# A change to a kernel

A Trainium2 kernel in raw Bass. Each change is traced through the code before it is run; then its result is given, and at the end why.

## The inputs

From the reference program:

~~~python
kernel_name = 'mk_gnn_preln_d1_gnn_r8_851e41'
_drawn_inputs = setup_inputs
def setup_inputs(seed: int=0):
    np.random.seed(seed)
    _w = jnp.asarray
    def _rec_inputs():
        import jax
        import jax.numpy as jnp
        _gk = jax.random.key(seed)
        x = -0.000202 + 1 * jax.random.normal(jax.random.fold_in(_gk, 1), (12500, 128), jnp.float32)
        src = jax.random.randint(jax.random.fold_in(_gk, 2), (200000,), 0, 12500, jnp.int32)
        dst = jnp.minimum((12500 * jax.random.uniform(jax.random.fold_in(_gk, 3), (200000,)) ** 2.0).astype(jnp.int32), 99999)
        _o = jnp.argsort(dst, stable=True)
        src = src[_o]
        dst = dst[_o]
        edge_attr_64 = 0.000155561 + 1.00019 * jax.random.normal(jax.random.fold_in(_gk, 11), (200000, 64), jnp.float32)
        return (x, src, dst, edge_attr_64)
    x, src, dst, edge_attr_64 = _rec_inputs()
    def _L0_gnn_setup():
        import jax, jax.numpy as jnp
        import numpy as np
        N_NODES, N_EDGES = (6250, 75000)
        NODE_DIM, EDGE_DIM = (128, 64)
        H, HD = (4, 32)
        key = jax.random.key(seed)
        k = jax.random.split(key, 6)
        node_features = jax.random.normal(k[0], (N_NODES, NODE_DIM), jnp.float32)
        edge_indices = jax.random.randint(k[1], (2, N_EDGES), 0, N_NODES, jnp.int32)
        edge_features = jax.random.normal(k[2], (N_EDGES, EDGE_DIM), jnp.float32)
        W_node = jax.random.normal(k[3], (H * HD, NODE_DIM), jnp.float32) / np.sqrt(NODE_DIM).astype(np.float32)
        W_edge = jax.random.normal(k[4], (H * HD, EDGE_DIM), jnp.float32) / np.sqrt(EDGE_DIM).astype(np.float32)
        a = jax.random.normal(k[5], (H, 3 * HD), jnp.float32)
        return {'node_features': node_features, 'edge_indices': edge_indices, 'edge_features': edge_features, 'W_node': W_node, 'W_edge': W_edge, 'a': a}
    _L0_gnn_all = _L0_gnn_setup()
    _L0_gnn_in = {k: v for k, v in _L0_gnn_all.items() if k in ('W_node', 'W_edge', 'a')}
    del _L0_gnn_all
    return {'x': x, 'src': src, 'dst': dst, 'edge_attr_64': edge_attr_64, 'L0_gnn_W_node': _L0_gnn_in['W_node'], 'L0_gnn_W_edge': _L0_gnn_in['W_edge'], 'L0_gnn_a': _L0_gnn_in['a']}
def setup_inputs(seed=0):
    import zlib
    import numpy as np
    out = dict(_drawn_inputs(seed))
    spreads = {}
    factors = {}
    for name, (base, spread) in spreads.items():
        noise = np.random.default_rng([zlib.crc32(name.encode()), seed]).standard_normal(out[name].shape)
        drawn = base * np.exp(spread * noise) if base else spread * noise
        out[name] = jnp.asarray(drawn.astype(out[name].dtype))
    for name, factor in factors.items():
        out[name] = (out[name] * factor).astype(out[name].dtype)
    return out
~~~

## The kernel

This version passes the check below. Parts that the changes do not touch are left out, as marked.

~~~python
import concourse.bass as bass
from concourse import mybir
from contextlib import ExitStack
N_NODES, N_EDGES, NODE_DIM, EDGE_DIM = 12500, 200000, 128, 64
HEADS, HD = 4, 32
P = 128
N_BLOCKS = -(-N_NODES // P)
N_TILES = -(-N_EDGES // P)
TB = -(-(N_TILES + N_BLOCKS - 1) // P)
NS = TB * P
GS = 16
NG = NS // GS
RING = 3
HS = HEADS * GS
ROW = NODE_DIM + HEADS
HC = HD + 1
ACC = HEADS * HC
PAD_DST = 1 << 20
NODE_GROUP = 7
N_NODE_GROUPS = N_BLOCKS // NODE_GROUP
EPS = 1e-5
def gat_kernel(nc, x, src, dst, ea, w_node, w_edge, a, out):
    f32, bf16, i32 = mybir.dt.float32, mybir.dt.bfloat16, mybir.dt.int32
    ALU = mybir.AluOpType
    ACT = mybir.ActivationFunctionType
    X = mybir.AxisListType.X
    ds = bass.ds
    table = nc.dram_tensor("node_table", [N_BLOCKS * P, ROW], f32, kind="Internal").ap()
    ctx = ExitStack()
    with ctx:
        def sb(name, shape, dt):
            return ctx.enter_context(nc.sbuf_tensor(name, shape, dt))
        def pb(name, shape, dt=f32):
            return ctx.enter_context(nc.psum_tensor(name, shape, dt))
        def sem(name):
            return ctx.enter_context(nc.semaphore(name))
# ... lines 37 to 44 left out
        eattr_t = sb("eattr_t", [P, 2, 4 * P], f32)
# ... lines 46 to 61 left out
        w_eatt = sb("w_eatt", [P, 2 * HEADS], f32)
# ... lines 63 to 68 left out
        tgt_slot = sb("tgt_slot", [P, 3 * HEADS, GS], bf16)
# ... lines 70 to 78 left out
        rel_r = sb("rel_r", [HS, RING, P], f32)
# ... lines 80 to 99 left out
        def v3(t, cols):
            return t.rearrange("p (a c) -> p a c", c=cols)
# ... lines 102 to 118 left out
        with ExitStack() as stage:
            def ssem(name):
                return stage.enter_context(nc.semaphore(name))
            def ssb(name, shape, dt):
                return stage.enter_context(nc.sbuf_tensor(name, shape, dt))
# ... lines 124 to 138 left out
            with nc.Block() as block:
                @block.sync
                def _(sp):
                    sp.dma_start(v3(i_dst, P), tiles(1)).then_inc(s_ints, 16)
                    sp.dma_start(v3(i_src, P), src.rearrange("(k q p) -> q k p", q=P, p=P)).then_inc(s_ints, 16)
                    sp.dma_start(v3(i_other, P), tiles(0)).then_inc(s_prev, 16)
                    sp.dma_start(wn[:, :], w_node).then_inc(s_w, 16)
                    for j in range(2):
                        sp.dma_start(we2[:, j, :], w_edge).then_inc(s_w, 16)
                    sp.wait_ge(s_amat0, 1)
                    for h in range(HEADS):
                        sp.dma_start(a_mat[h * HD:(h + 1) * HD, h:3 * HEADS:HEADS],
                                     a[h, :].rearrange("(s d) -> d s", s=3),
                                     allow_slow_non_contiguous=True).then_inc(s_a, 16)
                    sp.wait_ge(s_prev_free, 1)
                    sp.dma_start(v3(i_other, P), tiles(2)).then_inc(s_next, 16)
                @block.gpsimd
                def _(pool):
                    pool.memset(ident[:, :], 0.0).then_inc(s_id0, 1)
                    pool.wait_ge(s_id0, 1)
                    pool.affine_select(out=ident[:, :], in_=ident[:, :], compare_op=ALU.not_equal, fill=1.0,
                                       base=0, pattern=[[-1, P]], channel_multiplier=1).then_inc(s_id, 1)
                    for n, (view, pattern, base_, mult) in enumerate((
                            (i_iota, [[1, 2 * P]], 0, 0), (i_iota[:, 0:1], [[1, 1]], 0, 1),
                            (i_iota[:, 0:TB], [[P, TB]], 0, 1), (i_iota[:, 0:TB], [[P, TB]], 0, 0))):
                        if n:
                            pool.wait_ge(s_iota_free, n)
                        pool.iota(view, pattern=pattern, base=base_, channel_multiplier=mult).then_inc(s_iota, 1)
                    pool.wait_ge(s_iota_free, 4)
                    pool.iota(block_s[:, :].bitcast(i32), pattern=[[1, NS]], base=0, channel_multiplier=0).then_inc(s_iota, 1)
                    pool.wait_ge(s_iota_free, 5)
                    pool.iota(v3(block_s[:, :].bitcast(i32), P), pattern=[[P * P, TB], [1, P]], base=0,
                              channel_multiplier=P).then_inc(s_iota, 1)
                @block.vector
                def _(dve):
                    step = [0]
                    def link(ins):
                        step[0] += 1
                        ins.then_inc(s_dve, 1)
                        dve.wait_ge(s_dve, step[0])
                    V = nc.vector
                    V.memset(a_mat[:, :], 0.0).then_inc(s_amat0, 1)
# ... lines 181 to 239 left out
                    for k in range(TB):
# ... lines 241 to 249 left out
                        V.tensor_copy(i_lastkey[0:1, c], bank[3][0:1, P:2 * P])
                        V.tensor_scalar(start_row[:, c], bank[3][0:1, 2 * P:3 * P], float(P), None, ALU.mult).then_inc(s_selfree, 1)
                    dve.wait_ge(s_selfree, 2 * TB)
                    link(V.tensor_scalar(block_1h[:, :], block_s[:, :], pcol[:, 0:1], None, ALU.is_equal))
# ... lines 254 to 271 left out
                def _(pe):
                    T = nc.tensor
                    pe.wait_ge(s_id, 1)
                    pe.wait_ge(s_w, 48)
                    pe.wait_ge(s_a, 16 * HEADS)
                    T.transpose(bank[4][:, 0:P], wn[:, :], ident[:, :])
                    T.matmul(bank[4][:, P:P + 2 * HEADS], wn[:, :], a_mat[:, 0:2 * HEADS], start=True, stop=True)
                    T.matmul(bank[4][:, 2 * P:2 * P + HEADS], we2[:, :, :].rearrange("p a d -> p (a d)"),
                             a_mat[:, 2 * HEADS:], start=True, stop=True).then_inc(s_wt_ps, 1)
                    for n, colsof in enumerate((lambda k: v3(t_b, P)[:, k, P - 1:P], lambda k: cnt[:, k:k + 1])):
                        pe.wait_ge(s_rowsrc, n + 1)
                        for c in range(4):
                            if 4 * n + c:
                                pe.wait_ge(s_rowfree, 4 * n + c)
                            for k in range(4 * c, min(4 * c + 4, TB)):
                                last = T.transpose(bank[0][0:1, (k % 4) * P:(k % 4 + 1) * P], colsof(k), ident[:, :])
                            last.then_inc(s_tp, 1)
                        pe.wait_ge(s_row, n + 1)
                        for k in range(TB):
                            last = T.matmul(bank[1][:, 16 * n + k:16 * n + k + 1], rowscan[0:1, k * P:(k + 1) * P], ones[0:1, 0:1],
                                            start=True, stop=True)
                        last.then_inc(s_colps, 1)
                    def bc(t):
                        return t.broadcast_to((P, P))
                    for k in range(TB):
                        parts = [(k - 1, P), (k, 0)] if k else [(0, 0)]
                        pe.wait_ge(s_sel, k + 1)
                        for half, quantities in enumerate((
                                (lambda i: v3(t_src, P)[:, i, :], lambda i: v3(t_dst, P)[:, i, :],
                                 lambda i: v3(t_a, P)[:, i, :], lambda i: bc(base[:, i:i + 1])),
                                (lambda i: bc(v3(t_dst, P)[:, i, 0:1]), lambda i: bc(v3(t_dst, P)[:, i, P - 1:P]),
                                 lambda i: bc(tile_no[:, i:i + 1])))):
                            if k:
                                pe.wait_ge(s_selfree, 2 * (k - 1) + half + 1)
                            for n, q in enumerate(quantities):
                                for i, off in parts:
                                    last = T.matmul(bank[2 + half][:, n * P:(n + 1) * P], q(i), sel[:, i, off:off + P],
                                                    start=(i == parts[0][0]), stop=(i == k))
                            last.then_inc(s_selps, 1)
        with ExitStack() as stage:
            def ssem(name):
                return stage.enter_context(nc.semaphore(name))
            def ssb(name, shape, dt):
                return stage.enter_context(nc.sbuf_tensor(name, shape, dt))
            W = NODE_GROUP
            WP = NODE_DIM + 2 * HEADS
            WD = W * NODE_DIM
# ... lines 319 to 334 left out
            with nc.Block() as block:
                @block.sync
                def _(sp):
                    def load(g, q):
                        sp.dma_start(xg[:, q, :, :], x_g[g, :, :, :] if isinstance(g, int) else x_g[ds(g, 1), :, :, :].rearrange("g p i d -> (g p) i d")).then_inc(s_x[q], 16)
                    def store(g, q):
                        sp.dma_start(tab_g[g, :, :, :] if isinstance(g, int) else tab_g[ds(g, 1), :, :, :].rearrange("g p i d -> (g p) i d"), rows[:, q, :, :]).then_inc(s_rows[q], 16)
                    load(0, 0)
                    load(1, 1)
                    for g in range(N_NODE_GROUPS):
                        if g + 2 < N_NODE_GROUPS:
                            sp.wait_ge(s["centered"], g + 1)
                            load(g + 2, g % 2)
                        sp.wait_ge(s["rows1"], g + 1)
                        store(g, g % 2)
                    for q in range(2):
                        sp.wait_ge(s_rows[q], 16 * (N_NODE_GROUPS // 2))
                @block.vector
                def _(dve):
                    V = nc.vector
                    V.memset(acc[:, :], 0.0).then_inc(s_acc0, 1)
                    def evacuate(g, q):
                        dve.wait_ge(s["h_ps"], g + 1)
                        if g >= 2:
                            dve.wait_ge(s_rows[q], 16 * (g // 2))
                        for b in range(2):
                            last = V.tensor_copy(rows[:, q, 3 * b:3 * b + 3, :], v3(bank[2 + b][:, 0:3 * WP], WP)[:, :, 0:ROW])
                        last.then_inc(s["rows6"], 1)
                        V.tensor_copy(rows[:, q, 6, :], h_bank(6)[:, 0:ROW]).then_inc(s["rows1"], 1)
                        for b in range(2):
                            V.tensor_copy(tgt[:, g * W + 3 * b:g * W + 3 * b + 3, :], v3(bank[2 + b][:, 0:3 * WP], WP)[:, :, ROW:WP])
                        V.tensor_copy(tgt[:, g * W + 6, :], h_bank(6)[:, ROW:WP]).then_inc(s["tgt"], 1)
                    for g in range(N_NODE_GROUPS):
                        q = g % 2
                        dve.wait_ge(s_x[q], 16 * (g // 2 + 1))
                        V.reduce_sum(st[:, 0, :], xg[:, q, :, :], X).then_inc(s["sum"], 1)
                        dve.wait_ge(s["sum"], g + 1)
                        V.tensor_scalar(st[:, 1, :], st[:, 0, :], 1.0 / NODE_DIM, None, ALU.mult).then_inc(s["mean"], 1)
                        dve.wait_ge(s["mean"], g + 1)
                        V.tensor_tensor(xc[:, :, :], xg[:, q, :, :], bcw(st[:, 1, :]), ALU.subtract).then_inc(s["centered"], 1)
                        dve.wait_ge(s["squared"], g + 1)
                        V.reduce_sum(st[:, 2, :], sq[:, :, :], X).then_inc(s["varsum"], 1)
                        dve.wait_ge(s["varsum"], g + 1)
                        V.tensor_scalar(st[:, 3, :], st[:, 2, :], 1.0 / NODE_DIM, EPS, ALU.mult, ALU.add).then_inc(s["var"], 1)
                        dve.wait_ge(s["std"], g + 1)
                        V.reciprocal(st[:, 5, :], st[:, 4, :]).then_inc(s["rstd"], 1)
                        dve.wait_ge(s["rstd"], g + 1)
                        if g:
                            dve.wait_ge(s["hn_t_ps"], g)
                        V.tensor_tensor(hn[:, :, :], xc[:, :, :], bcw(st[:, 5, :]), ALU.mult).then_inc(s["hn"], 1)
                        if g:
                            evacuate(g - 1, 1 - q)
                    evacuate(N_NODE_GROUPS - 1, (N_NODE_GROUPS - 1) % 2)
                    dve.wait_ge(s["tgt"], N_NODE_GROUPS)
                    n = 0
                    full = tgt[:, :, :].rearrange("p b h -> p (b h)")
                    for i in range(3):
                        part = tgt_parts[:, i, :, :].rearrange("p b h -> p (b h)")
                        V.tensor_copy(part, full).then_inc(s_split, 1)
                        n += 1
                        dve.wait_ge(s_split, n)
                        if i < 2:
                            V.tensor_tensor(tres[:, i, :], full, part, ALU.subtract).then_inc(s_split, 1)
                            n += 1
                            dve.wait_ge(s_split, n)
                            full = tres[:, i, :]
                    dve.wait_ge(s_ttps, 1)
                    V.tensor_copy(tgt_t[0:N_BLOCKS, :, :], ps_oht[0:N_BLOCKS, 0:3 * HEADS, :]).then_inc(s_split, 1)
                @block.scalar
                def _(act):
                    S = nc.scalar
                    for g in range(N_NODE_GROUPS):
                        act.wait_ge(s["centered"], g + 1)
                        if g:
                            act.wait_ge(s["varsum"], g)
                        S.activation(sq[:, :, :], xc[:, :, :], ACT.Square).then_inc(s["squared"], 1)
                        act.wait_ge(s["var"], g + 1)
                        S.activation(st[:, 4, :], st[:, 3, :], ACT.Sqrt).then_inc(s["std"], 1)
                        act.wait_ge(s["hn_t_ps"], g + 1)
                        if g:
                            act.wait_ge(s["h_ps"], g)
                        S.activation(hn_t[:, 0:4 * P], bank[0][:, :], ACT.Relu)
                        S.activation(hn_t[:, 4 * P:], bank[1][:, 0:3 * P], ACT.Relu).then_inc(s["hn_t"], 1)
                @block.tensor
                def _(pe):
                    T = nc.tensor
                    for g in range(N_NODE_GROUPS):
                        pe.wait_ge(s["hn"], g + 1)
                        if g:
                            pe.wait_ge(s["hn_t"], g)
                        for n in range(W):
                            last = T.transpose(bank[n // 4][:, (n % 4) * P:(n % 4 + 1) * P], hn[:, n, :], ident[:, :])
                        last.then_inc(s["hn_t_ps"], 1)
                        pe.wait_ge(s["hn_t"], g + 1)
                        if g:
                            pe.wait_ge(s["tgt"], g)
                        for n in range(W):
                            last = T.matmul(h_bank(n), hn_t[:, n * P:(n + 1) * P], w_proj[:, :], start=True, stop=True)
                        last.then_inc(s["h_ps"], 1)
                    pe.wait_ge(s_split, 5)
                    for c in range(3 * HEADS):
                        last = T.transpose(ps_oht[0:N_BLOCKS, c, :], tgt_parts[:, c // HEADS, :, c % HEADS], ident_b[:, :])
                    last.then_inc(s_ttps, 1)
        E_BANK = bank[0:2]
        EDGE_BANK, ROW_BANK = bank[2], bank[3]
        SUM_BANK = bank[4:6]
        ps_tgt_slot = E_BANK[0][:, 0:3 * HEADS * GS]
        ps_att_r, ps_rel_r = E_BANK[1][0:HS, 0:P], E_BANK[1][0:HS, P:2 * P]
        ps_se_flat = EDGE_BANK[:, 0:HS]
        ps_se = ps_se_flat.rearrange("p (s h) -> p h s", h=HEADS)
        ps_te = EDGE_BANK[:, 64:64 + HS]
        ps_lrow, ps_frow = ROW_BANK[0:1, 0:HS], ROW_BANK[0:1, 64:64 + HS]
        ps_cols = ROW_BANK[0:HS, 128:130]
        ps_drop = ROW_BANK[:, 132:132 + HEADS]
        ps_m = ROW_BANK[:, 192:192 + HS]
        with ExitStack() as stage:
            def ssem(name):
                return stage.enter_context(nc.semaphore(name))
            s_ea = [ssem(f"eattr_loaded{q}") for q in range(RING)]
            s_g = [ssem(f"rows_gathered{q}") for q in range(RING)]
            names = ("idx relg onehot onehot_b oht_ps oht eattr_ps eattr_t0 eattr_t1 tgt_slot_ps tgt_slot se_ps u te_ps z att "
                     "rowsT_ps att_r rel_r same fwd rmax ends_ps thru lmax mfwd fcont mbase mrun cfirst clast drop carry "
                     "cols_ps from_first from_last rm1 mx m_ps arg ex enm alpha_arg alpha scaled lastex vals_h vals sum_ps added "
                     "pool_go pe_go").split()
# ... lines 459 to 461 left out
            def flat(t):
                return t.rearrange("p h s -> p (h s)")
            class Group:
                def __init__(self, k, i=None):
                    self.n = k if i is None else i * RING + k
                    self.uses = k // RING if i is None else i + k // RING
                    self.slot = k % RING
                    self.first = i is None and k == 0
            BATCHES = [list(range(t, min(t + 3, GS))) for t in range(0, GS, 3)]
            ENDS = [b[-1] for b in BATCHES]
            FRONT = RING + 2
            assert (NG - FRONT) % RING == 0
            with nc.Block() as block:
                @block.sync
                def _(sp):
                    def body(g, wait=True):
                        for part in range(GS // 8):
                            _, starts = nc.values_load_multi_w_load_instructions(
                                start_row[0:1, ds(g.n * GS + 8 * part, 8)], engines=[mybir.EngineType.SP], min_val=0,
                                max_val=(N_TILES - 1) * P, skip_runtime_bounds_check_because="tile numbers times 128")
                            if part == 0 and wait:
                                sp.wait_ge(s["eattr_ps"], g.n - (RING - 1))
                            for j in range(8):
                                sp.dma_start(eattr[:, g.slot, 8 * part + j, :], ea[ds(starts[j], P), :]).then_inc(s_ea[g.slot], 16)
                    for k in range(FRONT):
                        body(Group(k), wait=k >= RING)
                    with sp.Fori(0, (NG - FRONT) // RING) as i:
                        for k in range(RING):
                            body(Group(FRONT + k, i))
                @block.gpsimd
                def _(pool):
                    def body(g, wait=True):
                        pool.wait_ge(s["idx"], g.n + 1)
                        if wait:
                            pool.wait_ge(s["vals"], g.n - (RING - 1))
                        pool.sem_inc(s["pool_go"], 1)
                        for j in range(GS):
                            nc.gpsimd.indirect_dma_start(
                                out=gath[:, g.slot, j, :], out_offset=None, in_=table,
                                in_offset=bass.IndirectOffsetOnAxis(ap=idx[:, g.slot, j:j + 1], axis=0)).then_inc(s_g[g.slot], 16)
                    for k in range(FRONT):
                        body(Group(k), wait=k >= RING)
                    with pool.Fori(0, (NG - FRONT) // RING) as i:
                        for k in range(RING):
                            body(Group(FRONT + k, i))
                def iterations(eng, start, body, finish):
                    start(Group(0))
                    body(Group(0), None, Group(1))
                    body(Group(1), Group(0), Group(2))
                    with eng.Fori(0, (NG - FRONT) // RING) as i:
                        for k in range(2, 2 + RING):
                            body(Group(k, i), Group(k - 1, i), Group(k + 1, i))
                    for k in range(NG - RING, NG):
                        body(Group(k), Group(k - 1), Group(k + 1) if k + 1 < NG else None)
                    finish(Group(NG - 1))
                @block.tensor
                def _(pe):
                    T = nc.tensor
                    def edge_transposes(g):
                        pe.wait_ge(s_ea[g.slot], (g.uses + 1) * (16 * GS))
                        for t in range(2):
                            if not g.first:
                                pe.wait_ge(s["tgt_slot" if t == 0 else "rel_r"], g.n)
                            for j in range(4):
                                last = T.transpose(E_BANK[t][:, j * P:(j + 1) * P],
                                                   eattr[:, g.slot, 8 * t + 2 * j:8 * t + 2 * j + 2, :].rearrange("p a d -> p (a d)"), ident[:, :])
                        last.then_inc(s["eattr_ps"], 1)
                    def slot_targets(g):
                        pe.wait_ge(s["eattr_t0"], g.n + 1)
                        for c in range(3 * HEADS):
                            last = T.matmul(ps_tgt_slot[:, c * GS:(c + 1) * GS], tgt_t[0:N_BLOCKS, c, :],
                                            block_1h[0:N_BLOCKS, ds(g.n * GS, GS)], start=True, stop=True)
                        last.then_inc(s["tgt_slot_ps"], 1)
                    def edge_parts(g):
                        if not g.first:
                            pe.wait_ge(s["z"], g.n)
                        for t in range(2):
                            pe.wait_ge(s[f"eattr_t{t}"], g.n + 1)
                            for j in range(4):
                                c = 4 * t + j
                                last = T.matmul(ps_se_flat[:, 8 * c:8 * c + 8], eattr_t[:, t, j * P:(j + 1) * P], w_eatt[:, :],
                                                start=True, stop=True)
                        last.then_inc(s["se_ps"], 1)
                    def onehot_transposes(g):
                        pe.wait_ge(s["onehot_b"], g.n + 1)
                        if not g.first:
                            pe.wait_ge(s["oht"], g.n)
                        for j in range(GS):
                            last = T.transpose(ps_oht[:, j, :], onehot_b[:, j, :], ident_b[:, :])
                        last.then_inc(s["oht_ps"], 1)
                    def target_parts(g):
                        pe.wait_ge(s["oht"], g.n + 1)
                        pe.wait_ge(s["tgt_slot"], g.n + 1)
                        pe.wait_ge(s["u"], g.n + 1)
                        for j in range(GS):
                            for part in range(3):
                                last = T.matmul(ps_te[:, HEADS * j:HEADS * (j + 1)], onehot_t[:, j, :],
                                                tgt_slot[:, HEADS * part:HEADS * (part + 1), j], start=(part == 0), stop=(part == 2))
                        last.then_inc(s["te_ps"], 1)
                    def to_rows(g):
                        pe.wait_ge(s["att"], g.n + 1)
                        pe.sem_inc(s["pe_go"], 1)
                        T.transpose(ps_att_r, flat(att[:, g.slot, :, :]), ident[:, :])
                        T.transpose(ps_rel_r, flat(relg[:, :, :]), ident[:, :]).then_inc(s["rowsT_ps"], 1)
                    def ends(g):
                        pe.wait_ge(s["rmax"], g.n + 1)
                        if not g.first:
                            pe.wait_ge(s["enm"], g.n)
                        pe.sem_inc(s["pe_go"], 1)
                        T.transpose(ps_lrow, rmax[:, P - 1:P], ident[0:HS, 0:HS])
                        T.transpose(ps_frow, rmax[:, 0:1], ident[0:HS, 0:HS]).then_inc(s["ends_ps"], 1)
                    def to_columns(g):
                        pe.wait_ge(s["drop"], g.n + 1)
                        T.matmul(ps_cols[:, 0:1], flat(cfirst[0:1, :, :]), ones[0:1, 0:1], start=True, stop=True)
                        T.matmul(ps_cols[:, 1:2], flat(clast[0:1, :, :]), ones[0:1, 0:1], start=True, stop=True)
                        T.matmul(ps_drop, ones[0:1, :], drop[0:1, :], start=True, stop=True).then_inc(s["cols_ps"], 1)
                    def maxima(g):
                        pe.wait_ge(s["mx"], g.n + 1)
                        pe.wait_ge(s["alpha_arg"], g.n + 1)
                        pe.sem_inc(s["pe_go"], 1)
                        T.transpose(ps_m, mx[:, :], ident[0:HS, 0:HS]).then_inc(s["m_ps"], 1)
                    def sums(g, batch):
                        if g is None:
                            return
                        if batch == 0:
                            pe.wait_ge(s["vals"], g.n + 1)
                        if batch >= 2:
                            pe.wait_ge(s["added"], g.n * GS + (ENDS[batch - 2] + 1))
                        elif not g.first:
                            pe.wait_ge(s["added"], g.n * GS + (ENDS[batch - 2] + 1 - GS))
                        for j in BATCHES[batch]:
                            last = T.matmul(SUM_BANK[batch % 2][:, (j % 3) * ACC:(j % 3 + 1) * ACC], onehot[:, g.slot, j, :],
                                            vals[:, j, :], start=True, stop=True)
                        last.then_inc(s["sum_ps"], 1)
                    def body(g, prev, nxt):
                        def ahead(step):
                            if nxt:
                                step(nxt)
                        ahead(edge_transposes)
                        ahead(slot_targets)
                        sums(prev, 0)
                        ends(g)
                        sums(prev, 1)
                        ahead(edge_parts)
                        sums(prev, 2)
                        ahead(onehot_transposes)
                        to_columns(g)
                        sums(prev, 3)
                        maxima(g)
                        ahead(target_parts)
                        sums(prev, 4)
                        sums(prev, 5)
                        ahead(to_rows)
                    def start(g):
                        for step in (edge_transposes, slot_targets, edge_parts, onehot_transposes, target_parts, to_rows):
                            step(g)
                    iterations(pe, start, body, lambda g: [sums(g, b) for b in range(len(BATCHES))])
                @block.scalar
                def _(act):
                    S = nc.scalar
                    for k in range(RING):
                        S.copy(idx[:, k, :], src_s[:, k * GS:(k + 1) * GS]).then_inc(s["idx"], 1)
                    def edges_out(g):
                        act.wait_ge(s["eattr_ps"], g.n + 1)
                        if not g.first:
                            act.wait_ge(s["se_ps"], g.n)
                        for t in range(2):
                            S.copy(eattr_t[:, t, :], E_BANK[t][:, :]).then_inc(s[f"eattr_t{t}"], 1)
                        act.wait_ge(s["tgt_slot_ps"], g.n + 1)
                        if not g.first:
                            act.wait_ge(s["te_ps"], g.n)
                        S.copy(flat(tgt_slot[:, :, :]), ps_tgt_slot).then_inc(s["tgt_slot"], 1)
                    def onehot_cast(g):
                        act.wait_ge(s["onehot"], g.n + 1)
                        if not g.first:
                            act.wait_ge(s["oht_ps"], g.n)
                        S.copy(onehot_b[:, :, :], onehot[:, g.slot, :, :]).then_inc(s["onehot_b"], 1)
                    def onehot_out(g):
                        act.wait_ge(s["oht_ps"], g.n + 1)
                        S.copy(onehot_t[:, :, :], ps_oht[:, :, :]).then_inc(s["oht"], 1)
                    def rows_out(g):
                        act.wait_ge(s["rowsT_ps"], g.n + 1)
                        S.activation(att_r[:, g.slot, :], ps_att_r, ACT.Relu).then_inc(s["att_r"], 1)
                        S.copy(rel_r[:, g.slot, :], ps_rel_r).then_inc(s["rel_r"], 1)
                    def exponentials(g):
                        act.wait_ge(s["arg"], g.n + 1)
                        S.activation(ex[:, :, :], arg[:, :, :], ACT.Exp).then_inc(s["ex"], 1)
                        S.activation(flat(enm[:, :, :]), ps_m, ACT.Exp, scale=-1.0).then_inc(s["enm"], 1)
                        if not g.first:
                            act.wait_ge(s["scaled"], g.n)
                        S.activation(alpha[:, :], alpha_arg[:, :], ACT.Exp).then_inc(s["alpha"], 1)
                    def next_idx(g):
                        act.wait_ge(s_g[g.slot], (g.uses + 1) * (16 * GS))
                        S.copy(idx[:, g.slot, :], src_s[:, ds((g.n + RING) * GS, GS)]).then_inc(s["idx"], 1)
                    def body(g, prev, nxt):
                        if nxt:
                            edges_out(nxt)
                            onehot_cast(nxt)
                            onehot_out(nxt)
                        exponentials(g)
                        if nxt:
                            rows_out(nxt)
                        if not (isinstance(g.n, int) and g.n + RING >= NG):
                            next_idx(g)
                    def start(g):
                        for step in (edges_out, onehot_cast, onehot_out, rows_out):
                            step(g)
                    iterations(act, start, body, lambda g: None)
                @block.vector
                def _(dve):
                    V = nc.vector
                    n1 = HEADS * (GS + 1)
                    thru_v = thru[0:1, 0:n1].rearrange("p (h s) -> p h s", h=HEADS)
                    def slots(g):
                        return ds(g.n * GS, GS)
                    def load_blocks(g):
                        blocks = []
                        for part in range(GS // 8):
                            _, b = nc.values_load_multi_w_load_instructions(
                                block_row[0:1, ds(g.n * GS + 8 * part, 8)], engines=[mybir.EngineType.DVE], min_val=0,
# ... lines 682 to 705 left out
                    def make_onehot(g):
                        dve.wait_ge(s["relg"], g.n + 1)
                        V.tensor_tensor(onehot[:, g.slot, :, :], iota[:, 0:P].unsqueeze(1).broadcast_to((P, GS, P)),
                                        relg[:, 0, :].unsqueeze(2).broadcast_to((P, GS, P)), ALU.is_equal).then_inc(s["onehot"], 1)
                    def add_source(g):
                        dve.wait_ge(s["se_ps"], g.n + 1)
                        dve.wait_ge(s_g[g.slot], (g.uses + 1) * (16 * GS))
                        V.tensor_tensor(u[:, :, :], gath[:, g.slot, :, NODE_DIM:ROW].rearrange("p s h -> p h s"), ps_se, ALU.add).then_inc(s["u"], 1)
                    def add_target(g):
                        dve.wait_ge(s["u"], g.n + 1)
                        dve.wait_ge(s["te_ps"], g.n + 1)
                        V.tensor_tensor(z[:, :, :], u[:, :, :], ps_te.rearrange("p (s h) -> p h s", h=HEADS), ALU.add).then_inc(s["z"], 1)
                    def leaky(g):
                        dve.wait_ge(s["z"], g.n + 1)
                        V.scalar_tensor_tensor(out=flat(att[:, g.slot, :, :]), in0=flat(z[:, :, :]), scalar=0.2,
                                               in1=flat(z[:, :, :]), op0=ALU.mult, op1=ALU.max).then_inc(s["att"], 1)
                    def same_key(g):
                        dve.wait_ge(s["rel_r"], g.n + 1)
                        r = rel_r[:, g.slot, :]
                        V.tensor_tensor(same[:, 1:P], r[:, 1:P], r[:, 0:P - 1], ALU.is_equal).then_inc(s["same"], 1)
                    def run_max_forward(g):
                        dve.wait_ge(s["same"], g.n + 1)
                        V.tensor_tensor_scan(fmax[:, :], same[:, 0:P], att_r[:, g.slot, :], 0.0, ALU.mult, ALU.max).then_inc(s["fwd"], 1)
                    def run_max(g):
                        dve.wait_ge(s["fwd"], g.n + 1)
                        V.tensor_tensor_scan(rmax[:, ::-1], same[:, P:0:-1], fmax[:, ::-1], 0.0, ALU.mult, ALU.max).then_inc(s["rmax"], 1)
                    def thru_flags(g):
                        V.tensor_copy(thru_v[:, :, 1:GS + 1], bsh(thru_row[0:1, slots(g)])).then_inc(s["thru"], 1)
# ... lines 734 to 752 left out
                    def ends_out(g):
# ... lines 754 to 756 left out
                        V.tensor_tensor(drop[:, :], lmax[:, :, 0], mrun[:, :, 0], ALU.subtract).then_inc(s["drop"], 1)
                    def carry_over(g):
                        dve.wait_ge(s["drop"], g.n + 1)
                        V.tensor_copy(lmax[:, :, 0:1], mrun[:, :, GS:GS + 1]).then_inc(s["carry"], 1)
# ... lines 761 to 765 left out
                    def alpha_argument(g):
                        if not g.first:
                            dve.wait_ge(s["alpha"], g.n)
                        V.tensor_scalar(alpha_arg[:, :], ps_drop, first_ind[:, ds(g.n, 1)], None, ALU.mult).then_inc(s["alpha_arg"], 1)
                    def max_first(g):
                        dve.wait_ge(s["from_first"], g.n + 1)
                        V.tensor_tensor(rm1[:, :], rmax[:, :], from_first[:, :], ALU.max).then_inc(s["rm1"], 1)
                    def max_last(g):
                        dve.wait_ge(s["rm1"], g.n + 1)
                        dve.wait_ge(s["from_last"], g.n + 1)
                        V.tensor_tensor(mx[:, :], rm1[:, :], from_last[:, :], ALU.max).then_inc(s["mx"], 1)
                    def exponent(g):
                        dve.wait_ge(s["m_ps"], g.n + 1)
                        V.tensor_tensor(flat(arg[:, :, :]), flat(att[:, g.slot, :, :]), ps_m, ALU.subtract).then_inc(s["arg"], 1)
                    vh = vals[:, :, :].rearrange("p s (h c) -> p s h c", h=HEADS)
                    def weighted_rows(g):
                        dve.wait_ge(s["ex"], g.n + 1)
                        if not g.first:
                            dve.wait_ge(s["sum_ps"], g.n * len(BATCHES))
                        V.tensor_tensor(vh[:, :, :, 0:HD], gath[:, g.slot, :, 0:NODE_DIM].rearrange("p s (h c) -> p s h c", h=HEADS),
                                        ex[:, :, :].rearrange("p h s -> p s h").unsqueeze(3).broadcast_to((P, GS, HEADS, HD)), ALU.mult).then_inc(s["vals_h"], 1)
                    def last_edges(g):
                        dve.wait_ge(s["enm"], g.n + 1)
                        V.tensor_tensor(lastex[:, :, :], enm[:, :, :], bsh(last_s[:, slots(g)]), ALU.mult).then_inc(s["lastex"], 1)
                    def weights(g):
                        dve.wait_ge(s["lastex"], g.n + 1)
                        dve.wait_ge(s["vals_h"], g.n + 1)
                        V.tensor_tensor(vh[:, :, :, HD], ex[:, :, :].rearrange("p h s -> p s h"), lastex[:, :, :].rearrange("p h s -> p s h"),
                                        ALU.add).then_inc(s["vals"], 1)
                    def body(g, prev, nxt):
                        if nxt:
                            group_keys(nxt)
                        same_key(g)
                        run_max_forward(g)
                        if nxt:
                            make_onehot(nxt)
                        blocks = load_blocks(prev) if prev else None
                        left = list(range(GS)) if prev else []
                        def adds(n):
                            for _ in range(n):
                                if left:
                                    add(prev, blocks, left.pop(0))
                        run_max(g)
                        if prev:
                            rescale(prev, blocks)
                        thru_flags(g)
                        adds(2)
                        end_values(g)
                        adds(1)
                        ends_forward(g)
                        adds(1)
                        ends_base(g)
                        adds(1)
                        ends_backward(g)
                        adds(1)
                        ends_out(g)
                        adds(2)
                        carry_over(g)
                        spread_ends(g)
                        alpha_argument(g)
                        max_first(g)
                        adds(1)
                        max_last(g)
                        if nxt:
                            add_source(nxt)
                        adds(2)
                        exponent(g)
                        adds(2)
                        weighted_rows(g)
                        last_edges(g)
                        adds(1)
                        weights(g)
                        if nxt:
                            add_target(nxt)
                            adds(1)
                            leaky(nxt)
                        adds(GS)
                    def start(g):
                        for step in (group_keys, make_onehot, add_source, add_target, leaky):
                            step(g)
                    def finish(g):
                        blocks = load_blocks(g)
                        rescale(g, blocks)
                        for j in range(GS):
                            add(g, blocks, j)
                    iterations(dve, start, body, finish)
        with ExitStack() as stage:
            def ssem(name):
                return stage.enter_context(nc.semaphore(name))
            def ssb(name, shape, dt):
                return stage.enter_context(nc.sbuf_tensor(name, shape, dt))
            W = 2 * NODE_GROUP
# ... lines 858 to 864 left out
            with nc.Block() as block:
                @block.sync
                def _(sp):
                    for g in range(n_out):
                        if g >= 2:
                            sp.wait_ge(s_y, g - 1)
                        sp.dma_start(xo[:, g % 2, :, :], x_g[g, :, :, :]).then_inc(s_x[g % 2], 16)
                @block.scalar
                def _(act):
                    for g in range(n_out):
                        act.wait_ge(s_y, g + 1)
                        act.dma_start(out_g[g, :, :, :], yo[:, g % 2, :, :]).then_inc(s_out[g % 2], 16)
                    for q in range(2):
                        act.wait_ge(s_out[q], 16 * len(range(q, n_out, 2)))
                @block.vector
                def _(dve):
                    V = nc.vector
                    for g in range(n_out):
                        q = g % 2
                        a4 = acc_b[:, g * W:(g + 1) * W, :].rearrange("p b (h c) -> p (b h) c", h=HEADS)
                        V.tensor_scalar(den[:, 0, :], a4[:, :, HD], 0.0, None, ALU.is_equal).then_inc(s_e, 1)
                        dve.wait_ge(s_e, g + 1)
                        V.tensor_tensor(den[:, 1, :], a4[:, :, HD], den[:, 0, :], ALU.add).then_inc(s_d, 1)
                        dve.wait_ge(s_d, g + 1)
                        V.reciprocal(den[:, 0, :], den[:, 1, :]).then_inc(s_r, 1)
                        dve.wait_ge(s_r, g + 1)
                        if g >= 2:
                            dve.wait_ge(s_out[q], 16 * (g // 2))
                        y3 = yo[:, q, :, :].rearrange("p b (h c) -> p (b h) c", h=HEADS)
                        V.tensor_tensor(y3, a4[:, :, 0:HD], den[:, 0, :].unsqueeze(2).broadcast_to((P, W * HEADS, HD)), ALU.mult).then_inc(s_m, 1)
                        dve.wait_ge(s_m, g + 1)
                        dve.wait_ge(s_x[q], 16 * (g // 2 + 1))
                        V.tensor_tensor(yo[:, q, :, :], yo[:, q, :, :], xo[:, q, :, :], ALU.add).then_inc(s_y, 1)
def kernel(**inputs):
# ... lines 899 to 914 left out
    args = [nc.dram_tensor(n, v.shape, mybir.dt.from_np(v.dtype), kind="ExternalInput").ap() for n, v in arrays.items()]
    out = nc.dram_tensor("out_dram", (N_BLOCKS * P, NODE_DIM), mybir.dt.float32, kind="ExternalOutput").ap()
# ... lines 917 to 920 left out
~~~

## The check

Each version is built for the chip and then run in the instruction-level simulator with its race detector on. The run must end, and the outputs must be finite and agree with the reference within bounds. A version can fail by a data race, a semaphore race, a deadlock, NaN or inf, wrong values, a read of memory that it has not written, or a refusal by the build. The simulator fills memory that was never written with NaN and refuses most reads of bytes that still belong to an earlier tile.

## Change 1, to the kernel above

~~~diff
--- before.py
+++ after.py
@@ -442,7 +442,7 @@
         ps_att_r, ps_rel_r = E_BANK[1][0:HS, 0:P], E_BANK[1][0:HS, P:2 * P]
         ps_se_flat = EDGE_BANK[:, 0:HS]
         ps_se = ps_se_flat.rearrange("p (s h) -> p h s", h=HEADS)
-        ps_te = EDGE_BANK[:, 64:64 + HS]
+        ps_te = E_BANK[0][:, 256:256 + HS]
         ps_lrow, ps_frow = ROW_BANK[0:1, 0:HS], ROW_BANK[0:1, 64:64 + HS]
         ps_cols = ROW_BANK[0:HS, 128:130]
         ps_drop = ROW_BANK[:, 132:132 + HEADS]
@@ -521,7 +521,7 @@
                         pe.wait_ge(s_ea[g.slot], (g.uses + 1) * (16 * GS))
                         for t in range(2):
                             if not g.first:
-                                pe.wait_ge(s["tgt_slot" if t == 0 else "rel_r"], g.n)
+                                pe.wait_ge(s["z" if t == 0 else "rel_r"], g.n)
                             for j in range(4):
                                 last = T.transpose(E_BANK[t][:, j * P:(j + 1) * P],
                                                    eattr[:, g.slot, 8 * t + 2 * j:8 * t + 2 * j + 2, :].rearrange("p a d -> p (a d)"), ident[:, :])
@@ -532,16 +532,16 @@
                             last = T.matmul(ps_tgt_slot[:, c * GS:(c + 1) * GS], tgt_t[0:N_BLOCKS, c, :],
                                             block_1h[0:N_BLOCKS, ds(g.n * GS, GS)], start=True, stop=True)
                         last.then_inc(s["tgt_slot_ps"], 1)
-                    def edge_parts(g):
-                        if not g.first:
-                            pe.wait_ge(s["z"], g.n)
-                        for t in range(2):
-                            pe.wait_ge(s[f"eattr_t{t}"], g.n + 1)
-                            for j in range(4):
-                                c = 4 * t + j
-                                last = T.matmul(ps_se_flat[:, 8 * c:8 * c + 8], eattr_t[:, t, j * P:(j + 1) * P], w_eatt[:, :],
-                                                start=True, stop=True)
-                        last.then_inc(s["se_ps"], 1)
+                    def edge_parts(g, t):
+                        if t == 0 and not g.first:
+                            pe.wait_ge(s["u"], g.n)
+                        pe.wait_ge(s[f"eattr_t{t}"], g.n + 1)
+                        for j in range(4):
+                            c = 4 * t + j
+                            last = T.matmul(ps_se_flat[:, 8 * c:8 * c + 8], eattr_t[:, t, j * P:(j + 1) * P], w_eatt[:, :],
+                                            start=True, stop=True)
+                        if t == 1:
+                            last.then_inc(s["se_ps"], 1)
                     def onehot_transposes(g):
                         pe.wait_ge(s["onehot_b"], g.n + 1)
                         if not g.first:
@@ -552,7 +552,6 @@
                     def target_parts(g):
                         pe.wait_ge(s["oht"], g.n + 1)
                         pe.wait_ge(s["tgt_slot"], g.n + 1)
-                        pe.wait_ge(s["u"], g.n + 1)
                         for j in range(GS):
                             for part in range(3):
                                 last = T.matmul(ps_te[:, HEADS * j:HEADS * (j + 1)], onehot_t[:, j, :],
@@ -594,27 +593,33 @@
                                             vals[:, j, :], start=True, stop=True)
                         last.then_inc(s["sum_ps"], 1)
                     def body(g, prev, nxt):
-                        def ahead(step):
+                        def ahead(step, *more):
                             if nxt:
-                                step(nxt)
+                                step(nxt, *more)
                         ahead(edge_transposes)
                         ahead(slot_targets)
                         sums(prev, 0)
                         ends(g)
                         sums(prev, 1)
-                        ahead(edge_parts)
+                        ahead(onehot_transposes)
+                        ahead(edge_parts, 0)
+                        to_columns(g)
                         sums(prev, 2)
-                        ahead(onehot_transposes)
-                        to_columns(g)
+                        maxima(g)
+                        ahead(edge_parts, 1)
+                        ahead(target_parts)
                         sums(prev, 3)
-                        maxima(g)
-                        ahead(target_parts)
                         sums(prev, 4)
                         sums(prev, 5)
                         ahead(to_rows)
                     def start(g):
-                        for step in (edge_transposes, slot_targets, edge_parts, onehot_transposes, target_parts, to_rows):
-                            step(g)
+                        edge_transposes(g)
+                        slot_targets(g)
+                        onehot_transposes(g)
+                        edge_parts(g, 0)
+                        edge_parts(g, 1)
+                        target_parts(g)
+                        to_rows(g)
                     iterations(pe, start, body, lambda g: [sums(g, b) for b in range(len(BATCHES))])
                 @block.scalar
                 def _(act):
@@ -809,7 +814,7 @@
                         if prev:
                             rescale(prev, blocks)
                         thru_flags(g)
-                        adds(2)
+                        adds(1)
                         end_values(g)
                         adds(1)
                         ends_forward(g)
@@ -819,21 +824,19 @@
                         ends_backward(g)
                         adds(1)
                         ends_out(g)
-                        adds(2)
-                        carry_over(g)
+                        adds(1)
                         spread_ends(g)
                         alpha_argument(g)
                         max_first(g)
+                        carry_over(g)
+                        max_last(g)
                         adds(1)
-                        max_last(g)
-                        if nxt:
-                            add_source(nxt)
-                        adds(2)
                         exponent(g)
                         adds(2)
                         weighted_rows(g)
                         last_edges(g)
-                        adds(1)
+                        if nxt:
+                            add_source(nxt)
                         weights(g)
                         if nxt:
                             add_target(nxt)
~~~

### Trace

1. Hunks in order.
 - `ps_te` moves from `EDGE_BANK[:, 64:128]` (bank 2) to `E_BANK[0][:, 256:320]` (bank 0).
 - `edge_transposes`, t=0: the wait on `tgt_slot` becomes a wait on `z`.
 - `edge_parts` takes `t`. The wait `z >= g.n` becomes `u >= g.n`, at t=0 only. `se_ps` is incremented at t=1.
 - `target_parts` loses `pe.wait_ge(s["u"], g.n + 1)`.
 - Tensor `body` and `start` are reordered, and `ahead` takes extra arguments.
 - Vector `body`: `adds(2)` before `end_values` becomes `adds(1)`. After `ends_out`, `adds(2)` becomes `adds(1)`. `carry_over` moves behind `max_first`. `max_last` follows it directly. The `adds(2)` before `exponent` goes, and one `adds(1)` stays there. `add_source(nxt)` moves behind `last_edges`, replacing an `adds(1)`.

2. Bank 0 layout. `ps_tgt_slot` is 3*4*16 = 192 fp32 columns, 0..191. `ps_te` is 256..319, inside the 512 columns of the bank, and does not overlap. The transposes of t=0 write all 512 columns, so they must follow the read of `ps_te` by `add_target`. For n = g+1 the wait is `z >= g+1`, which is met when `add_target(g)` has completed. Is the dropped `tgt_slot` wait still covered? `z(g)` waits on `te_ps(g)`, and `target_parts(g)` waits on `tgt_slot >= g+1`, so ScalarE's read of `ps_tgt_slot` is ordered through that chain. Covered.

3. Does any engine read bank 0 while `target_parts(n)` writes it? ScalarE's `E_BANK[0]` copy precedes `slot_targets` through `eattr_t0`, and its `ps_tgt_slot` copy precedes through `tgt_slot`. VectorE's `ps_te` read waits on `te_ps`. After `target_parts`, the Tensor queue writes the sum banks and then bank 1 in `to_rows`. The Trainium skill's PSUM page asks for protection by bank and quadrant, and these waits give it on bank 0.

4. Accumulation bits. Each `j` in `target_parts` runs parts 0, 1, 2 in a row, with start at part 0 and no other group open in bank 0 in between. A start clears bits, not data, and finished columns keep their sums. Sound.

5. Bank 2 now holds only `ps_se`. Its one printed reader is `add_source`, which increments `u`. `edge_parts(n, 0)` waits `u >= g+1`, so the read of group g is finished. t=1 follows in the same queue. The removed `u` wait in `target_parts` guarded only the shared bank, and that function no longer writes bank 2. `eattr_t` reuse stays under `se_ps >= g.n` in `edges_out`.

6. `carry_over` waits on `drop >= g.n+1` and writes `lmax[:, :, 0:1]`. Its new place is later than before. Printed lines show `to_columns` reading `cfirst`, `clast` and `drop`, not `lmax`. The bodies of `spread_ends` and `ends_out` are partly left out, so nothing more is concluded there.

7. Can the two reordered queues block each other? First the Tensor side. `BATCHES` over range(0, 16, 3) gives 0-2, 3-5, 6-8, 9-11, 12-14, 15, so `ENDS = [2, 5, 8, 11, 14, 15]`. The waits on `added` in `sums` for prev = p, from batch 2 on, are:
 - batch 2: `added >= 16p + 3`
 - batch 3: `16p + 6`
 - batch 4: `16p + 9`
 - batch 5: `16p + ENDS[3] + 1 = 16p + 12`
 `add` itself is left out, but these formulas and its use with `j` in range(GS) fix 16 increments per group, one per slot.

8. Vector side, first trip with a previous group: `body(Group(1), Group(0), Group(2))`. Running total of adds for group 0: 1 before `end_values`, 2 before `ends_forward`, 3 before `ends_base`, 4 before `ends_backward`, 5 before `ends_out`, 6 before `spread_ends`. No add lies between `spread_ends` and `max_last`. Then come one add (7), `exponent`, and `adds(2)` (9), then `weighted_rows(g)`.

9. Do the earlier stages proceed? Adds 0..5 need batches 0 and 1, which the Tensor queue issues before `to_columns(1)`. `to_columns` waits on `drop`, reached after five adds. Batch 2 waits `added >= 3`: met. `maxima(1)` waits `mx` and `alpha_arg`, both reached with six adds. Adds 6, 7 and 8 use batch 2, already issued before `maxima`. `exponent` gets `m_ps`. So VectorE arrives at `weighted_rows(1)` with `added = 9`.

10. Tensor queue after `maxima(1)`: `edge_parts(2, 1)` and `target_parts(2)` need ScalarE's `edges_out(2)` and `onehot_out(2)`, which stand before `exponentials(1)`, so they pass. Batch 3 needs 6 and batch 4 needs 9: both pass, and `sum_ps` reaches 5. Batch 5 needs `added >= 12` and only 9 have been made. The queue stops there.

11. What does `weighted_rows(1)` wait for? `dve.wait_ge(s["ex"], 2)` passes: ScalarE runs `exponentials(1)` after `arg`. Then `if not g.first: dve.wait_ge(s["sum_ps"], g.n * len(BATCHES))` asks for `sum_ps >= 6`. The sixth increment comes only from batch 5. The next adds in the Vector queue, `adds(1)` after `add_target(nxt)` and then `adds(GS)`, all stand behind this wait. VectorE waits on batch 5, and batch 5 waits on three more adds: a closed cycle.

12. Cross-check of the count against the passing order: 2, 3, 4, 5, 6, 8, 9, 11, then 13 before `weighted_rows`. 13 is at least 12, so batch 5 could go. The lines between the two Vector hunks (`adds(1)`, `ends_base(g)`, `adds(1)`) are unchanged and already counted, so the new total stays 9. Four adds were lost ahead of that wait, and only one could be spared.

13. Could another queue free it? `sum_ps` is incremented only in `sums`. `added` belongs to the Vector adds. The first `body`, for group 0, has no prev and `left = []`, so it supplies no spare increments. `rescale` is left out, but an extra `added` there would break the 16 per group that `g.n * GS` demands.

14. Remaining place: `add_source(nxt)` behind `last_edges` needs `se_ps(2)`, issued before the Tensor stall, so it adds no cycle of its own. It is simply never reached.

15. Weighing: the PSUM move and its wait changes hold on the printed lines. The thinned adds give a cycle that depends on counts, not timing, and it is met at group 1 on every schedule. The forecast is a hang: TensorE at `added >= 12`, VectorE at `sum_ps >= 6`.

Verdict before the run: it deadlocks (chance of passing: 3 in 100).

### Result

The version deadlocked.

~~~text
DeadlockException: Deadlock detected!
simulate(): machine quiescent with 14 timeline(s) still parked — deadlock:
  Core 0: PE waits for DVE, DVE waits for PE.
  The program has branches, so an instruction said to be still to come may never run.
  Core 0: PE is stuck at I-3263 (Matmult, kernel.py:592): added (Sem199) is 9 and must be >= 12. DVE I-4572 (TensorTensor, kernel.py:706) would add 1, but comes 10 instructions after I-4558, where DVE is stuck; 118 more instructions would add to it.
  Core 0: DVE is stuck at I-4558 (TensorTensor, kernel.py:790): sum_ps (Sem198) is 5 and must be >= 6. PE I-3263 (Matmult, kernel.py:592) would add 1, but PE is stuck at it; 42 more instructions would add to it.
  Core 0: PL is stuck at I-2680 (EventSemaphore, just before kernel.py:499): idx (Sem150) is 4 and must be >= 5. ACT I-4178 (TensorCopy, kernel.py:660) would add 1, but co
~~~

## Trying a fix

Step 11 found this cycle: PE stands at `added` 9 of 12, before batch 5, and DVE at `sum_ps` 5 of 6, in `weighted_rows`. A repair must supply three adds ahead of that wait; placed behind `exponent`, they leave the earlier thinning and reordering intact.

~~~diff
--- before.py
+++ after.py
@@ -833,5 +833,5 @@
                         adds(1)
                         exponent(g)
-                        adds(2)
+                        adds(5)
                         weighted_rows(g)
                         last_edges(g)
~~~

The total before `weighted_rows` becomes 12, exactly what batch 5 asks. The new adds, 9 to 11, use batch 3, which needs only `added` at 6 and follows `target_parts`, whose inputs ScalarE supplies before `exponentials`. So no new cycle appears. With no spare add, the count is tight but does not depend on timing. The remaining risk is a hidden race around the moved `ps_te` or `carry_over`, whose left-out neighbours cannot be checked; the printed waits look sufficient. Chance of passing: 88 in 100.

The patched version passed the check.

The run confirms that 12 adds ahead of `weighted_rows` let the kernel end and pass the check; the patched version was not run on a chip. The patch cures the fault: PE now gets the count it waits for. It gives back three of the four adds taken from ahead of that wait and keeps the PSUM move and the reordering. That adds 9 to 11 need no batch after batch 3 rests on `add`, whose body is left out; the run agrees with it. On the printed waits another place is `adds(1)` before `exponent`, raised to `adds(4)`; that form was not run.

## Why change 1 failed

The rule comes from the code's semaphore arithmetic: where a wait in one queue can be met only after another engine has received increments from that same queue, those increments must stand ahead of the wait. Before the change, 13 adds preceded `weighted_rows`, one more than batch 5 asks.

A chip would hang too: the program's own waits cannot be met, and the Trainium skill's page on debugging hangs names unsatisfiable semaphore waits as a cause. No run on a chip is shown.

The trace in hindsight. The forecast was right. Steps 8, 10 and 11 decided it, and they hold, as does step 12's recount. Steps 7 and 13 inferred 16 increments per group while `add` and `rescale` are left out; the message's `added` of 9 supports the count at the stall, and the patched version ends with it. The stop at group 1 could not settle steps 2 to 5 on the moved `ps_te` and its waits. The patched version keeps those lines and passes, so the check found no fault in them. Step 6 left `carry_over` open; the patched version keeps its new place and passes too.

To carry over. When work interleaved on one engine's queue is thinned or moved past a wait, total the increments made before that wait and compare them with what the other engine needs to supply it, here 12 adds before `sum_ps >= 6`.
